# A change to a kernel

A Trainium2 kernel in raw Bass. Each change is traced through the code before it is run; then its result is given, and at the end why.

## The inputs

From the reference program:

~~~python
kernel_name = 'mk_xattn_ffn_d4_seqx_r8_81a8c9'
~~~

The reference program's inputs, by name, type and shape:

~~~text
x: float32 [8, 128, 512]
ctx_4096: float32 [8, 128, 512]
itok_BxS2_0_2047: int32 [8, 128]
mask_1x1xSxS2_ff0: float32 [1, 1, 128, 128]
L0_xattn_Wq: float32 [512, 512]
L0_xattn_Wk: float32 [512, 128]
L0_xattn_Wv: float32 [512, 128]
L0_xattn_Wo: float32 [512, 512]
L0_ffn_gate_t: int32 [1792, 512]
L0_ffn_up_t: int32 [1792, 512]
L0_ffn_down_t: int32 [512, 1792]
L0_ffn_gate_s: float32 [1792]
L0_ffn_up_s: float32 [1792]
L0_ffn_down_s: float32 [512]
L1_xattn_Wq: float32 [512, 4096]
L1_xattn_Wk: float32 [512, 1024]
L1_xattn_Wv: float32 [512, 1024]
L1_xattn_Wo: float32 [4096, 512]
L1_xattn_q_norm_w: float32 [128]
L1_xattn_k_norm_w: float32 [128]
L1_ffn_router_w: float32 [8, 512]
L1_ffn_router_b: float32 [8]
L1_ffn_A: float32 [8, 16, 512]
L1_ffn_Bm: float32 [8, 512, 16]
L2_xattn_Wq: float32 [512, 512]
L2_xattn_Wk: float32 [512, 128]
L2_xattn_Wv: float32 [512, 128]
L2_xattn_Wo: float32 [512, 512]
L2_ffn_W_gate: float32 [512, 8]
L2_ffn_b_gate: float32 [8]
L2_ffn_W_e: float32 [8, 512, 512]
L2_ffn_b_e: float32 [8, 512]
L3_xattn_q_proj_w: float32 [4096, 512]
L3_xattn_k_proj_w: float32 [1024, 512]
L3_xattn_v_proj_w: float32 [1024, 512]
L3_xattn_o_proj_w: float32 [512, 4096]
L3_xattn_q_norm_w: float32 [128]
L3_xattn_k_norm_w: float32 [128]
L3_ffn_base_w: float32 [512, 512]
L3_ffn_base_b: float32 [512]
L3_ffn_A: float32 [64, 512]
L3_ffn_B: float32 [16, 512, 64]
L3_ffn_router_w: float32 [16, 512]
~~~

## The kernel

This version passes the check below. Parts that the changes do not touch are left out, as marked.

~~~python
from contextlib import ExitStack
import numpy as np
import concourse.bass as bass
from concourse import mybir
F32 = mybir.dt.float32
F16 = mybir.dt.float16
BF16 = mybir.dt.bfloat16
I32 = mybir.dt.int32
U32 = mybir.dt.uint32
ALU = mybir.AluOpType
ACT = mybir.ActivationFunctionType
AXX = mybir.AxisListType.X
P = 128
B = 8
S = 128
T = B * S
D = 512
DC = D // P
G = 8
HPG = 4
ND = 16
# ... lines 22 to 28 left out
UNSCALE = 1.0 / WSCALE
# ... lines 30 to 81 left out
ITEMS = weight_items()
# ... lines 83 to 90 left out
    for k, at in zip(items, (8, 24, 58)):
# ... lines 92 to 113 left out
def build(nc, ins, out):
    ctx = ExitStack()
    with ctx:
        def sb(name, shape, dt):
            return ctx.enter_context(nc.sbuf_tensor(name, [P] + shape, dt))
        def sem(name):
            return ctx.enter_context(nc.semaphore(name))
# ... lines 121 to 136 left out
        qn = sb("qn", [D], F32)
# ... lines 138 to 165 left out
        cosw, sinw = sb("cosw", [B, ND], F32), sb("sinw", [B, ND], F32)
        inv_total_n = sb("inv_total_n", [2, 16], F32)
        negmax_n = sb("negmax_n", [32], F32)
        hid = sb("hid", [2, D], F32)
        hid_flat = hid[:, :, :].rearrange("p a b -> p (a b)")
# ... lines 171 to 176 stand in the diff
        max_rows = bd_flat[:, 2048:3072].bitcast(BF16).rearrange("p (a b) -> p a b", a=2)
        q_parts = hid_flat[:, :].bitcast(F16)
        k_parts = squares[:, 0:256].bitcast(F16)
        q_part_slots, k_part_slots = (t.rearrange("p (c m s d) -> p s m c d", m=2, s=4, d=ND) for t in (q_parts, k_parts))
        def v_heads(t):
            return t[:, :, 0:G * (ND + 1)].rearrange("p v (g d) -> p v g d", g=G)
# ... lines 183 to 207 left out
        def q_bank(p):
            return bank[S0 if p in (1, 3) else Q]
        def quad(q):
            return bank[q][:, :].rearrange("p (b c) -> p b c", b=4)
# ... lines 212 to 218 stand in the diff
            return bank[q][:, :].bitcast(F16)
        def c(name):
            a, b = COLS[name]
            return const[:, a:b]
        ident = c("ident")
        def landed(k, p):
            src = raw[:, k % 2, 0:ITEMS[k][2]]
            if not ITEMS[k][5] and ITEMS[k][0] != "w_ffn0d":
                src = src.bitcast(I32)
            return src[:, piece_of(k, p)], WSCALE if ITEMS[k][5] else 1.0
# ... lines 229 to 231 left out
        x_loaded, const_loaded, expert_b_loaded, pos_loaded, wgate2_loaded = (
            sem(n) for n in ("x_loaded", "const_loaded", "expert_b_loaded", "pos_loaded", "wgate2_loaded"))
        ctx_loaded = [sem(f"ctx_loaded{i}") for i in range(2)]
        raw_loaded = [sem(f"raw_loaded{i}") for i in range(2)]
        hi_split, split_done = sem("hi_split"), sem("split_done")
        ctx_hi_split, ctx_split, wgate2_split = sem("ctx_hi_split"), sem("ctx_split"), sem("wgate2_split")
        qkv_used, out_used = sem("qkv_used"), sem("out_used")
        w_comb_ready = sem("w_comb_ready")
        ln_stats = sem("ln_stats")
        ln_aggr, ln_est, ln_act, ln_newton, ln_norm, ln_T, ln_hi, ln_lo = (
            sem(n) for n in ("ln_aggr", "ln_est", "ln_act", "ln_newton", "ln_norm", "ln_T", "ln_hi", "ln_lo"))
        (w_kvproj, w_qproj, w_kT, w_sums, w_scores, w_probsT, w_attn, w_out) = (
            sem("w_" + n) for n in ("kvproj", "qproj", "kT", "sums", "scores", "probsT", "attn", "outp"))
        w_sqlo = sem("w_sqlo")
        (w_exp, w_sqq, w_log, w_rms0, w_vhi, w_phi, w_qhi, w_khi, w_ohi) = (
            sem("w_" + n) for n in ("exp", "sqq", "log", "rms0", "vhi", "phi", "qhi", "khi", "ohi"))
        (w_masked, w_rowmax, w_max, w_inv, w_pnorm, w_meank, w_meanq, w_newton, w_vlo, w_plo, w_qlo, w_klo, w_olo, w_y) = (
            sem("w_" + n) for n in ("masked", "rowmax", "max", "inv", "pnorm", "meank", "meanq", "newton", "vlo", "plo",
                                    "qlo", "klo", "olo", "y"))
        (nb_projq, nb_proj, nb_turn_a, nb_turn_b, nb_turn_k, nb_maxT, nb_oT, nb_out) = (
            sem("nb_" + n) for n in ("projq", "proj", "turn_a", "turn_b", "turn_k", "maxT", "oT", "outp"))
# ... lines 253 to 263 stand in the diff
        f0_split_hi = sem("f0_split_hi")
        rt_z, rt_copy, rt_step, rt_exp, rt_done = (sem("rt_" + n) for n in ("z", "copy", "step", "exp", "done"))
        mx_mixed, mx_T, mx_hi, mx_lo, mx_y, mx_add, base_b_added = (
            sem("mx_" + n) for n in ("mixed", "T", "hi", "lo", "y", "add", "base_b_added"))
        e_y, e_tmp, e_relu, e_add = (sem("e_" + n) for n in ("y", "tmp", "relu", "add"))
        stored = sem("stored")
# ... lines 270 to 296 left out
        def _(pool):
            def ones(n):
                pool.memset(vn_hi[:, :, :, ND], 1.0)
                pool.memset(vn_lo[:, :, :, ND], 0.0)
                pool.memset(bd_flat[:, 0:2048], 0.0)
                pool.wait_ge(ln_T, (4 * n + 1) * B)
                for m in range(2):
# ... lines 304 to 322 stand in the diff
                if j >= 4:
                    pool.wait_ge(ng_attn, J - 3)
                p32, hi, lo = p_ring(j)
# ... lines 326 to 341 stand in the diff
            pool.tensor_copy(chunk_rows[:, :, :], c("max_chunk").unsqueeze(2).broadcast_to([P, G, P]))
            pool.memset(max_parts[:, :], 0.0)
            pool.wait_ge(ctx_split, 2)
            ones(0)
# ... lines 346 to 350 left out
            pool.tensor_tensor(wgate2_lo[:, :], wgate2[:, :], wgate2_hi[:, :], ALU.subtract).then_inc(wgate2_split, 1)
# ... lines 352 to 354 left out
            for b in range(B):
                pool.wait_ge(ln_norm, 7 * B + b + 1)
                pool.tensor_tensor(x[:, b, :], x[:, b, :], c("base_b"), ALU.add).then_inc(base_b_added, 1)
        @block.tensor
        def _(pe):
# ... lines 360 to 369 left out
            def normed(n, early=None):
                for b in range(B):
# ... lines 372 to 374 left out
                    if b == 3 and n in (1, 5):
                        pe.wait_ge(nb_on, 2 * (n // 4 + 1) * B - 1)
# ... lines 377 to 387 left out
            def narrow(n, name):
# ... lines 389 to 393 left out
                def proj_q(b, half):
                    if half == 0:
                        pe.wait_ge(ln_lo, 2 * n * 2 * B + b + 1)
                        if b:
                            pe.wait_ge(nb_kst, n * B + b)
                    mm = passes(bank[Q][:, :], [(xnT_hi[:, k, tok(b)], xnT_lo[:, k, tok(b)], wqh[:, k, :], wql[:, k, :])
                                                for k in (2 * half, 2 * half + 1)], start=half == 0, stop=half == 1)
                    if half == 1:
# ... lines 402 to 429 stand in the diff
                        mm = pe.transpose(halves16(Q)[:, ch * P:(ch + 1) * P],
                                          k_parts[:, ch * P:(ch + 1) * P], ident_16[:, :])
                    mm.then_inc(nb_turn_k, 1)
                def scores(b, e):
                    BB = n * B + b
                    J = BB * G + e
                    if e == 0:
                        pe.wait_ge(nb_kst, BB + 1)
# ... lines 438 to 449 stand in the diff
                        mm = pe.matmul(s_bank(b, e)[:, i * 256:(i + 1) * 256], qst[:, b % 2, at:at + P],
# ... lines 451 to 457 stand in the diff
                    if g == 0:
                        pe.wait_ge(nb_max_rows, n * B + b + 1)
                    if j >= 2:
                        pe.wait_ge(ng_exp, n * UNITS + j - 1)
                    m, ch = divmod(g, 4)
                    to = bank[PT0 + j % 2][:, :]
                    pe.matmul(to, kst[:, b % 2, ch, m, :], qst[:, b % 2, ch * 512:(ch + 1) * 512], start=True, stop=False)
                    pe.matmul(to, chunk_rows[:, g, :], max_rows[:, b % 2, :], start=False, stop=True).then_inc(ng_turned, 1)
                def attend(j):
                    b, g = divmod(j, G)
                    BB = n * B + b
                    pe.wait_ge(ng_plo, n * UNITS + j + 1)
                    if g == 0:
                        pe.wait_ge(nb_vlo, BB + 1)
                        if b == 0:
                            pe.wait_ge(n_consts, n + 1)
# ... lines 474 to 476 left out
                    if g == 4 and b >= 1:
                        pe.wait_ge(nb_on, 2 * BB - 1)
                    p32, hi, lo = p_ring(j)
                    vh, vl = vn_hi[:, b % 4, g, :], vn_lo[:, b % 4, g, :]
                    for h in range(HPG):
                        at = (g % 4 * HPG + h) * (ND + 1)
# ... lines 483 to 485 left out
                def out_T(b):
                    pe.wait_ge(nb_on, 2 * (n * B + b) + 2)
# ... lines 488 to 490 left out
                def out_proj(b, half):
                    if half == 0:
                        pe.wait_ge(nb_olo, n * B + b + 1)
                        if b == 0:
                            weights("w_out" + name, 0)
                    wh = wo_hi[:, slot_o, :].rearrange("p (c n) -> p c n", c=DC)
                    wl = wo_lo[:, slot_o, :].rearrange("p (c n) -> p c n", c=DC)
                    mm = passes(o_bank(2 * b + 1)[:, :], [(oT_hi[:, k * P:(k + 1) * P], oT_lo[:, k * P:(k + 1) * P],
                                                           wh[:, k, :], wl[:, k, :]) for k in (2 * half, 2 * half + 1)],
                                start=half == 0, stop=half == 1)
                    if half == 1:
                        mm.then_inc(nb_out, 1)
                    if half == 1 and b == B - 1:
                        pe.wait_ge(nb_out, (n + 1) * B)
                        pe.sem_inc(out_used, 1)
                def early(b):
                    if b == 3:
                        weights("w_qkv" + name, 0)
                    if b in (3, 4):
                        proj_q(0, b - 3)
                    if b == 5 and n == 1:
                        proj_kv(0)
                if n == 0:
                    normed(0)
                    for b in (3, 4):
                        early(b)
                    pe.wait_ge(ctx_split, 2)
# ... lines 518 to 552 stand in the diff
                    slot = ITEMS[NUMBER["w_ffn0", j]][4] % 2
                    if v % 4 == 0 and parts[0] == 0:
                        weights("w_ffn0", j)
                    if v >= 2:
# ... lines 557 to 597 left out
            def wide(n, ln, name, tiles):
                par_a, par_o = ITEMS[NUMBER["w_qkv" + name, 0]][4] % 2, ITEMS[NUMBER["w_out" + name, 0]][4] % 2
                width = tiles * S
                def scores(U, s):
                    pe.wait_ge(w_klo, U + 1)
                    if s >= 1:
                        pe.wait_ge(w_exp, U)
                    half, b = s // 4 % 2, s % 4
                    for h in range(HPG):
                        bk, at = divmod(h * width, 512)
                        q = slice(h * 512 + b * S, h * 512 + (b + 1) * S)
                        mm = passes(bank[S0 + bk][:, at:at + width],
                                    [(qh_hi[:, half, q], qh_lo[:, half, q], kT_hi[:, 0:width], kT_lo[:, 0:width])])
                    mm.then_inc(w_scores, 1)
# ... lines 612 to 630 left out
                def project_q(i, U, s, parts=(0, 1)):
                    p = s + 5
                    half, h, sl = p // 4 % 2, p % 4, (par_a + p // B) % 2
# ... lines 634 to 670 left out
                def out_proj(U, s, i, half):
                    early = 2 if tiles == 2 else 3
                    r = (s - 1) % 16
                    sl = (par_o + r // B) % 2
                    if half == 0:
                        if r % B == 0:
                            pe.wait_ge(split_done, i * 4 + (NUMBER["w_out" + name, (s - 1) // B] + 1))
                        pe.wait_ge(w_olo, U)
                        if s >= 2:
                            pe.wait_ge(w_y, U - 1)
                    wh = wo_hi[:, sl, :].rearrange("p (c n) -> p c n", c=DC)
                    wl = wo_lo[:, sl, :].rearrange("p (c n) -> p c n", c=DC)
                    mm = passes(bank[Y][:, :], [(oT_hi[:, h * S:(h + 1) * S], oT_lo[:, h * S:(h + 1) * S],
                                                 wh[:, h, :], wl[:, h, :]) for h in (range(0, early), range(early, HPG))[half]],
                                start=half == 0, stop=half == 1)
                    if half == 1:
                        mm.then_inc(w_out, 1)
# ... lines 688 to 745 left out
            def turn_mixed(n, b, chunks):
# ... lines 747 to 749 left out
                for k in range(chunks):
                    at = bank[b % 2 if n == 0 else k // 4]
# ... lines 752 to 841 left out
        def _(act):
            def high(k, p, i=0):
# ... lines 844 to 851 left out
                src, scale = landed(k, p)
                act.activation(split_to(k, p)[0], src, ACT.Copy, scale=scale).then_inc(hi_split, 1)
# ... lines 854 to 859 left out
            def norm_root(n):
                inverse_roots(n, 0)
                for b in range(B):
                    if b == 2:
                        inverse_roots(n, 1)
                    act.wait_ge(ln_T, n * B + b + 1)
                    act.activation(xnT_hi[:, :, b * S:(b + 1) * S],
                                   bank[4 + b % 4][:, :].rearrange("p (c t) -> p c t", c=DC), ACT.Copy).then_inc(ln_hi, 1)
            def narrow(n, rope):
# ... lines 869 to 875 stand in the diff
                    else:
                        act.wait_ge(nb_projq, BB + 1)
                        src, scale = bank[Q][:, :], 0.25 * UNSCALE
# ... lines 879 to 888 stand in the diff
                    else:
                        src, scale = bank[KV][:, 0:P], UNSCALE
                    for slot in (0, 1):
                        op = act.activation(k_part_slots[:, slot], src.rearrange("p (m c d) -> p m c d", m=2, d=ND), ACT.Copy,
                                            scale=scale)
                    op.then_inc(nb_khi, 1)
                def v_part(b):
                    BB = n * B + b
                    act.wait_ge(nb_proj, BB + 1)
                    if rope:
                        act.wait_ge(nb_rope_k, b + 1)
                    if b >= 4:
                        act.wait_ge(ng_attn, (BB - 3) * G)
                    act.activation(vn_hi[:, b % 4, :, 0:ND], bank[KV][:, P:2 * P].rearrange("p (g d) -> p g d", d=ND), ACT.Copy,
                                   scale=UNSCALE).then_inc(nb_vhi, 1)
                def q_rows(b):
                    BB = n * B + b
                    act.wait_ge(nb_turn_a, BB + 1)
# ... lines 907 to 922 stand in the diff
                    if j >= 4:
                        act.wait_ge(ng_plo, J - 3)
                        act.wait_ge(ng_attn, J - 3)
                    p32, hi, lo = p_ring(j)
                    act.activation(p32, bank[PT0 + j % 2][:, :], ACT.Exp)
                    act.activation(hi, bank[PT0 + j % 2][:, :], ACT.Exp).then_inc(ng_exp, 1)
                def out_hi(b):
                    act.wait_ge(nb_oT, n * B + b + 1)
# ... lines 931 to 964 stand in the diff
                for v in range(4 * FP):
                    j, ch = v // 4, v // 2 % 2
                    act.wait_ge(f0_gu, v + 1)
# ... lines 968 to 974 left out
            def wide(n, tiles):
                width = tiles * S
                nr = 4 + tiles
                def step(i, s):
# ... lines 979 to 982 left out
                    def soft():
                        if 0 <= s < UNITS:
# ... lines 985 to 987 left out
                            for h in range(HPG):
                                bk, at = divmod(h * width, 512)
                                if tiles == 2:
                                    src, scale = bank[S0 + bk][:, at:at + width], rms_r[:, ring + h, s % 4:s % 4 + 1]
                                else:
                                    src, scale = masked[:, h * S:(h + 1) * S], 1.0
# ... lines 994 to 996 left out
                    def keys():
                        if has_k:
# ... lines 999 to 1007 left out
                            act.activation(v_hi[:, (s + 1) % 4, 0:width].rearrange("p (j s) -> p j s", j=tiles), kv[:, :, P:2 * P],
                                           ACT.Copy, scale=UNSCALE).then_inc(w_vhi, 1)
# ... lines 1010 to 1019 left out
                    def out_hi():
                        if 1 <= s <= UNITS:
# ... lines 1022 to 1024 left out
                            act.activation(oT_hi[:, :], bank[O][:, :], ACT.Copy).then_inc(w_ohi, 1)
# ... lines 1026 to 1079 left out
            def mix(n, chunks):
                for b in range(B):
# ... lines 1082 to 1084 left out
                    for k in range(0, chunks, 4):
                        w = min(4, chunks - k) * P
                        src = bank[b % 2 if n == 0 else k // 4]
# ... lines 1088 to 1129 left out
        def _(dve):
            def low(k, p, i=0):
                dve.wait_ge(hi_split, i * 4 * PIECES + (PIECES * k + p + 1))
                src, scale = landed(k, p)
# ... lines 1134 to 1137 left out
            def scale_down(j):
                k = NUMBER["w_ffn0d", j]
                dve.wait_ge(raw_loaded[k % 2], 16 * (k // 2 + 1))
                src = raw[:, k % 2, 0:1024].rearrange("p (c n) -> p c n", c=2)
                dve.scalar_tensor_tensor(src, src.bitcast(I32), WSCALE, c("down_s").unsqueeze(1).broadcast_to([P, 2, D]),
                                         ALU.mult, ALU.mult).then_inc(down_scaled, 1)
            def newton(x_, r0, t, r, done, at):
# ... lines 1145 to 1148 left out
                dve.scalar_tensor_tensor(r, t, 1.5, r0, ALU.add, ALU.mult).then_inc(done, 1)
# ... lines 1150 to 1152 left out
            def variances(n, g):
# ... lines 1154 to 1158 left out
                dve.tensor_scalar(ln_a[:, lo:hi], mv[:, lo:hi, 1], NORM_EPS, None, ALU.add).then_inc(ln_est, 1)
# ... lines 1160 to 1174 left out
            def low_part(n, b):
                dve.wait_ge(ln_hi, n * B + b + 1)
                dve.tensor_tensor(xnT_lo[:, :, b * S:(b + 1) * S], bank[4 + b % 4][:, :].rearrange("p (c t) -> p c t", c=DC),
                                  xnT_hi[:, :, b * S:(b + 1) * S], ALU.subtract).then_inc(ln_lo, 1)
# ... lines 1179 to 1193 left out
            def rope_tables():
# ... lines 1195 to 1213 left out
                link(dve.tensor_scalar(angle[:, :, 0, :], angle[:, :, 0, :], float(np.pi / 2), None, ALU.add))
# ... lines 1215 to 1222 left out
            def narrow(n, rope):
                def heads(ap, h):
                    return ap.rearrange("p (h d) -> p h d", h=h)
                def q_part(b):
                    BB = n * B + b
                    if rope:
                        cs, sn = cosw[:, b, :].unsqueeze(1), sinw[:, b, :].unsqueeze(1)
                        dve.wait_ge(nb_projq, BB + 1)
                        if b:
                            dve.wait_ge(nb_qn, b)
                        products(heads(bank[Q][:, :], 32), heads(rope_a, 32), heads(rope_b, 32), cs, sn, 32, nb_rope_q)
# ... lines 1234 to 1240 stand in the diff
                        op.then_inc(nb_qlo, 1)
                def products(s3, a3, b3, cs, sn, h, done):
                    dve.tensor_tensor(a3, s3, cs.broadcast_to([P, h, ND]), ALU.mult)
                    dve.tensor_tensor(b3[:, :, 0:8], s3[:, :, 8:16], sn[:, :, 0:8].broadcast_to([P, h, 8]), ALU.mult)
                    dve.tensor_tensor(b3[:, :, 8:16], s3[:, :, 0:8], sn[:, :, 8:16].broadcast_to([P, h, 8]),
                                      ALU.mult).then_inc(done, 1)
                def kv_part(b):
                    BB = n * B + b
                    if rope:
                        cs, sn = cosw[:, b, :].unsqueeze(1), sinw[:, b, :].unsqueeze(1)
                        dve.wait_ge(nb_proj, BB + 1)
                        if b:
                            dve.wait_ge(nb_kn, b)
                        products(heads(bank[KV][:, 0:P], G), heads(ropek_a[:, :], G), heads(ropek_b[:, :], G), cs, sn, G, nb_rope_k)
                    dve.wait_ge(nb_vhi, BB + 1)
                    if not rope:
                        dve.wait_ge(nb_khi, BB + 1)
# ... lines 1258 to 1263 stand in the diff
                        op.then_inc(nb_klo, 1)
                def q_rows(b):
                    BB = n * B + b
                    dve.wait_ge(nb_turn_b, BB + 1)
                    if b >= 2:
                        dve.wait_ge(ng_turned, (BB - 1) * G)
                    dve.tensor_copy(qst[:, b % 2, 1024:2048], halves16(KV)[:, :]).then_inc(nb_qst_b, 1)
                def row_max(b, g):
# ... lines 1272 to 1293 stand in the diff
                    if b >= 2:
                        dve.wait_ge(ng_turned, (BB - 1) * G)
                    dve.tensor_tensor(max_rows[:, b % 2, :].rearrange("p (h t) -> p h t", h=HPG),
                                      bank[S0][:, :].bitcast(BF16)[:, 0:P].unsqueeze(1).broadcast_to([P, HPG, P]),
                                      c("max_head").unsqueeze(2).broadcast_to([P, HPG, P]), ALU.mult).then_inc(nb_max_rows, 1)
                def normalise(b, half):
                    BB = n * B + b
                    t = 2 * BB + half
                    dve.wait_ge(ng_attn, BB * G + 4 * half + 4)
                    o = o_bank(2 * b + half)[:, 0:16 * (ND + 1)].rearrange("p (h d) -> p h d", h=16)
                    dve.reciprocal(inv_total_n[:, half, :], o[:, :, ND]).then_inc(nb_inv, 1)
                    dve.wait_ge(nb_inv, t + 1)
                    if BB:
                        dve.wait_ge(nb_oT, BB)
                    dve.tensor_tensor(heads(on[:, half * 256:(half + 1) * 256], 16), o[:, :, 0:ND],
                                      inv_total_n[:, half, :].unsqueeze(2).broadcast_to([P, 16, ND]), ALU.mult).then_inc(nb_on, 1)
                def out_lo(b):
                    dve.wait_ge(nb_ohi, n * B + b + 1)
                    dve.tensor_tensor(oT_lo[:, :], o_bank(2 * b + 1)[:, :], oT_hi[:, :], ALU.subtract).then_inc(nb_olo, 1)
                def add(b):
                    BB = n * B + b
                    dve.wait_ge(nb_out, BB + 1)
                    dve.scalar_tensor_tensor(x[:, b, :], o_bank(2 * b + 1)[:, :], UNSCALE, x[:, b, :], ALU.mult,
                                             ALU.add).then_inc(nb_y, 1)
# ... lines 1318 to 1347 stand in the diff
                    if g == 4 and b == B:
                        add(b - 1)
                    for k, pc in narrow_pieces(n, j - 1):
                        low(k, pc)
                dve.wait_ge(nb_y, (n + 1) * B)
            def ffn0():
                def hidden(v):
# ... lines 1355 to 1364 left out
                    where = slice(hf * 512, (hf + 1) * 512)
                    dve.tensor_copy(hid_hi[:, j % 2, ch, where], hid[:, v % 2, :]).then_inc(f0_split_hi, 1)
                    dve.wait_ge(f0_split_hi, v + 1)
                    dve.tensor_tensor(hid_lo[:, j % 2, ch, where], hid[:, v % 2, :], hid_hi[:, j % 2, ch, where],
                                      ALU.subtract).then_inc(f0_split, 1)
                def add(r):
                    b = r % B
                    dve.wait_ge(f0_y, r + 1)
                    if r >= B:
                        dve.wait_ge(f0_add, r - B + 1)
                    dve.scalar_tensor_tensor(x[:, b, :], bank[4 + r % 4][:, :], UNSCALE, x[:, b, :], ALU.mult,
                                             ALU.add).then_inc(f0_add, 1)
# ... lines 1377 to 1393 left out
            def wide(n, tiles, eps):
                width = tiles * S
                nr = 4 + tiles
                def step(i, s):
# ... lines 1398 to 1424 left out
                    def add():
                        if 2 <= s <= UNITS + 1:
                            dve.wait_ge(w_out, U - 1)
                            b = (s - 2) % B
                            dve.scalar_tensor_tensor(x[:, b, :], bank[Y][:, :], UNSCALE, x[:, b, :], ALU.mult,
                                                     ALU.add).then_inc(w_y, 1)
                    def normalise():
                        if 0 <= s < UNITS:
                            dve.wait_ge(w_exp, U + 1)
                            dve.reciprocal(inv_total[:, par, :], total[:, par, :]).then_inc(w_inv, 1)
                            dve.wait_ge(w_inv, U + 1)
                            for h in range(HPG):
                                pr = probs[:, par, h * width:(h + 1) * width]
                                op = dve.tensor_scalar(pr, pr, inv_total[:, par, h:h + 1], None, ALU.mult)
                            op.then_inc(w_pnorm, 1)
# ... lines 1440 to 1563 left out
            def mix(n, E, R, scale):
# ... lines 1565 to 1577 left out
                def mixed_low(b):
                    dve.wait_ge(mx_hi, n * B + b + 1)
                    hi, lo = mixT(n, b)
                    for k in range(0, chunks, 4):
                        w = min(4, chunks - k) * P
                        src = bank[b % 2 if n == 0 else k // 4]
                        op = dve.tensor_tensor(lo[:, k * P:k * P + w], src[:, 0:w], hi[:, k * P:k * P + w], ALU.subtract)
                    op.then_inc(mx_lo, 1)
                def add(b):
                    if n == 1:
                        dve.wait_ge(base_b_added, b + 1)
                    dve.wait_ge(mx_y, n * B + b + 1)
                    y = bank[2 + (b % 2 if n == 0 else b % 6)][:, :]
                    dve.scalar_tensor_tensor(x[:, b, :], y, scale, x[:, b, :], ALU.mult, ALU.add).then_inc(mx_add, 1)
# ... lines 1592 to 1734 left out
~~~

## The check

Each version is built for the chip and then run in the instruction-level simulator with its race detector on. The run must end, and the outputs must be finite and agree with the reference within bounds. A version can fail by a data race, a semaphore race, a deadlock, NaN or inf, wrong values, a read of memory that it has not written, or a refusal by the build. The simulator fills memory that was never written with NaN and refuses most reads of bytes that still belong to an earlier tile. The race detector takes semaphore waits and drains, with what follows from them, as order. Queue order serves between TensorE's matmuls and transposes, except in the row-tile case below; on another engine it does not order a compute instruction's write after an earlier compute instruction's read, whatever the distance. It also counts as data races, when nothing orders them, two engines on one PSUM bank and 32-partition quadrant, reads included; two matmuls from different row tiles of one tiling mode into one bank and quadrant; and two Pool instructions in which different Q7 cores both read or both write the same 16 partitions, the cores being counted from each operand's start partition. A wait on an engine's compute instruction covers its earlier compute instructions. Most reads of SBUF or PSUM bytes last written under another tensor's name are refused, padding included.

## Change 1, to the kernel above

~~~diff
--- before.py
+++ after.py
@@ -171,6 +171,7 @@
         ident_16, ident_b = sb("ident_16", [P], F16), sb("ident_b", [P], BF16)
         chunk_rows = sb("chunk_rows", [G, P], BF16)
         max_parts = sb("max_parts", [P], BF16)
+        max_slots = max_parts[:, :].rearrange("p (m z h t) -> p z t m h", m=2, z=2, t=2)[:, 0]
         qst = bd_hi
         bd_flat = bd_lo[:, :, :].rearrange("p a b -> p (a b)")
         kst = bd_flat[:, 0:2048].rearrange("p (a c m t) -> p a c m t", a=2, c=4, m=2)
@@ -212,7 +213,7 @@
         bank = [ctx.enter_context(nc.psum_tensor(f"bank{i}", [P, 512], F32)) for i in range(8)]
         Q, KV, S0, S1, PT0, PT1, O, Y = range(8)
         def s_bank(b, g):
-            return bank[(S0, PT0, PT1)[g % 3] if b == 0 else S0]
+            return bank[(S0, KV, PT0, PT1)[g % 4] if b == 0 else (S0, KV)[g % 2]]
         def o_bank(t):
             return bank[(S1, O, Y)[t % 3]]
         def halves16(q):
@@ -253,11 +254,12 @@
         (ng_scores, ng_turned, ng_attn) = (sem("ng_" + n) for n in ("scores", "turned", "attn"))
         (nb_vhi, nb_qhi, nb_khi, nb_qst_a, nb_kst, nb_ohi, ng_exp) = (
             sem(n) for n in ("nb_vhi", "nb_qhi", "nb_khi", "nb_qst_a", "nb_kst", "nb_ohi", "ng_exp"))
-        (nb_vlo, nb_rope_q, nb_rope_k, nb_qlo, nb_klo, nb_qst_b, nb_max_hi, nb_max_parts, nb_max_rows, nb_inv, nb_on, nb_olo,
+        (nb_vlo, nb_rope_q, nb_rope_k, nb_qlo, nb_klo, nb_qst_b, nb_max_hi, nb_max_lo, nb_max_rows, nb_inv, nb_on, nb_olo,
          nb_y, ng_max) = (
-            sem(n) for n in ("nb_vlo", "nb_rope_q", "nb_rope_k", "nb_qlo", "nb_klo", "nb_qst_b", "nb_max_hi", "nb_max_parts",
+            sem(n) for n in ("nb_vlo", "nb_rope_q", "nb_rope_k", "nb_qlo", "nb_klo", "nb_qst_b", "nb_max_hi", "nb_max_lo",
                              "nb_max_rows", "nb_inv", "nb_on", "nb_olo", "nb_y", "ng_max"))
-        n_consts, nb_qn, nb_kn, nb_parts, ng_plo = (sem(n) for n in ("n_consts", "nb_qn", "nb_kn", "nb_parts", "ng_plo"))
+        n_consts, nb_qn, nb_kn, nb_qparts, nb_kparts, ng_plo = (
+            sem(n) for n in ("n_consts", "nb_qn", "nb_kn", "nb_qparts", "nb_kparts", "ng_plo"))
         angles, sines = sem("angles"), sem("sines")
         f0_gu, f0_y, f0_silu, f0_hid, f0_split, down_scaled, f0_add = (
             sem("f0_" + n) for n in ("gu", "y", "silu", "hid", "split", "down_scaled", "add"))
@@ -304,19 +306,29 @@
                     pool.memset(k_part_slots[:, 3, m], 0.0)
                     op = pool.memset(q_part_slots[:, 3, m], 0.0)
                 op.then_inc(n_consts, 1)
-            def roped(b):
+            def roped_q(b):
                 pool.wait_ge(nb_rope_q, b + 1)
                 if b:
-                    pool.wait_ge(nb_parts, b)
+                    pool.wait_ge(nb_qparts, b)
                 pool.tensor_tensor(qn[:, :], rope_a, rope_b, ALU.add).then_inc(nb_qn, 1)
+            def roped_k(b):
                 pool.wait_ge(nb_rope_k, b + 1)
+                if b:
+                    pool.wait_ge(nb_kparts, b)
                 pool.tensor_tensor(kn[:, 0:P], ropek_a[:, :], ropek_b[:, :], ALU.add).then_inc(nb_kn, 1)
-            def parts_lo(b):
+            def q_lo(b):
+                pool.wait_ge(nb_qhi, b + 1)
+                pool.tensor_tensor(q_part_slots[:, 1], qn[:, :].rearrange("p (m c d) -> p m c d", m=2, d=ND),
+                                   q_part_slots[:, 0], ALU.subtract).then_inc(nb_qparts, 1)
+            def k_lo(b):
                 pool.wait_ge(nb_khi, b + 1)
-                pool.tensor_tensor(q_part_slots[:, 1], qn[:, :].rearrange("p (m c d) -> p m c d", m=2, d=ND),
-                                   q_part_slots[:, 0], ALU.subtract)
                 pool.tensor_tensor(k_part_slots[:, 2], kn[:, 0:P].rearrange("p (m c d) -> p m c d", m=2, d=ND),
-                                   k_part_slots[:, 0], ALU.subtract).then_inc(nb_parts, 1)
+                                   k_part_slots[:, 0], ALU.subtract).then_inc(nb_kparts, 1)
+            def max_lo(n, b):
+                BB = n * B + b
+                pool.wait_ge(nb_max_hi, BB + 1)
+                pool.tensor_tensor(max_slots[:, 1], negmax_n[:, :].rearrange("p (m h) -> p m h", m=2), max_slots[:, 0],
+                                   ALU.subtract).then_inc(nb_max_lo, 1)
             def probs_lo(n, j):
                 J = n * UNITS + j
                 pool.wait_ge(ng_exp, J + 1)
@@ -326,16 +338,25 @@
                 pool.tensor_tensor(lo, p32, hi, ALU.subtract).then_inc(ng_plo, 1)
             def narrow(n, rope):
                 if rope:
-                    roped(0)
-                    parts_lo(0)
+                    roped_q(0)
+                    q_lo(0)
+                    roped_k(0)
+                    k_lo(0)
                 for j in range(-G, UNITS):
                     b, g = divmod(j, G)
-                    if rope and g == 7 and b + 2 < B:
-                        parts_lo(b + 2)
+                    f, p = b + 1, b + 2
+                    if rope and g == 1 and 1 <= f < B:
+                        roped_k(f)
+                    if g == 7 and f < B:
+                        max_lo(n, f)
                     if j >= 0:
                         probs_lo(n, j)
-                    if rope and g == 6 and b + 2 < B:
-                        roped(b + 2)
+                    if rope and g == 1 and 1 <= f < B:
+                        k_lo(f)
+                    if rope and g == 6 and p < B:
+                        roped_q(p)
+                    if rope and g == 7 and p < B:
+                        q_lo(p)
             pool.wait_ge(const_loaded, 16)
             pool.tensor_copy(ident_16[:, :], ident)
             pool.tensor_copy(ident_b[:, :], ident)
@@ -402,28 +423,32 @@
                         mm.then_inc(nb_projq, 1)
                 def proj_kv(b):
                     if b:
-                        pe.wait_ge(nb_qst_b, n * B + b)
+                        pe.wait_ge(ng_max, (n * B + b) * G)
                     mm = passes(bank[KV][:, 0:256], [(ctxT_hi[:, k, tok(b)], ctxT_lo[:, k, tok(b)], wkh[:, k, :],
                                                       wkl[:, k, :]) for k in range(DC)])
                     mm.then_inc(nb_proj, 1)
                     if b == B - 1:
                         pe.wait_ge(nb_proj, (n + 1) * B)
                         pe.sem_inc(qkv_used, 1)
-                def turn_q(b):
+                def turn_q(b, half):
                     BB = n * B + b
-                    if n == 0:
-                        pe.wait_ge(nb_parts, b + 1)
+                    if half == 0:
+                        if n == 0:
+                            pe.wait_ge(nb_qparts, b + 1)
+                        else:
+                            pe.wait_ge(nb_qlo, b + 1)
+                        if b == 0:
+                            pe.wait_ge(n_consts, n + 1)
                     else:
-                        pe.wait_ge(nb_klo, b + 1)
-                    if b == 0:
-                        pe.wait_ge(n_consts, n + 1)
-                    pe.wait_ge(nb_vlo, BB + 1)
-                    for t in range(16):
-                        mm = pe.transpose(halves16(Q if t < 8 else KV)[:, t % 8 * P:(t % 8 + 1) * P],
-                                          q_parts[:, t * P:(t + 1) * P], ident_16[:, :])
-                        if t == 7:
-                            mm.then_inc(nb_turn_a, 1)
-                    mm.then_inc(nb_turn_b, 1)
+                        if n == 0:
+                            pe.wait_ge(nb_kparts, b + 1)
+                        else:
+                            pe.wait_ge(nb_klo, b + 1)
+                        pe.wait_ge(nb_vlo, BB + 1)
+                    for t in range(8):
+                        at = (8 * half + t) * P
+                        mm = pe.transpose(halves16((Q, KV)[half])[:, t * P:(t + 1) * P], q_parts[:, at:at + P], ident_16[:, :])
+                    mm.then_inc((nb_turn_a, nb_turn_b)[half], 1)
                 def turn_k(b):
                     pe.wait_ge(nb_qst_a, n * B + b + 1)
                     for ch in range(4):
@@ -438,12 +463,12 @@
                         pe.wait_ge(nb_qst_b, BB + 1)
                         if b:
                             pe.wait_ge(nb_max_rows, BB)
-                    if b == 0 and e == 1:
+                    if b == 0 and e == 2:
                         pe.wait_ge(ln_lo, 4 * n * B + 6)
-                    if b == 0 and e >= 3:
-                        pe.wait_ge(ng_max, J - 2)
+                    if b == 0 and e >= 4:
+                        pe.wait_ge(ng_max, J - 3)
                     elif b:
-                        pe.wait_ge(ng_max, J)
+                        pe.wait_ge(ng_max, J - 1)
                     ch, two = divmod(e, 2)
                     for i in range(2):
                         at = (ch * HPG + 2 * two + i) * P
@@ -451,7 +476,7 @@
                                        kst[:, b % 2, ch].rearrange("p m t -> p (m t)"), start=True, stop=True)
                     mm.then_inc(ng_scores, 1)
                 def turn_max(b):
-                    pe.wait_ge(nb_max_parts, n * B + b + 1)
+                    pe.wait_ge(nb_max_lo, n * B + b + 1)
                     pe.transpose(bank[S0][:, :].bitcast(BF16)[:, 0:P], max_parts[:, :], ident_b[:, :]).then_inc(nb_maxT, 1)
                 def turned_scores(j):
                     b, g = divmod(j, G)
@@ -518,35 +543,37 @@
                     proj_kv(0)
                 else:
                     normed(4, early)
+                first = (0, 0, 0, 0, 0, 3, 6, 8)
                 for j in range(-G, UNITS + 4):
                     b, g = divmod(j, G)
                     f, p = b + 1, b + 2
-                    if 2 <= g <= 5 and f < B:
-                        scores(f, 2 * g - 4)
                     if 0 <= j < UNITS:
                         turned_scores(j)
+                    if 4 <= g <= 6 and f < B:
+                        scores(f, first[g])
                     if 2 <= j <= UNITS + 1:
                         attend(j - 2)
-                    if g == 0 and b >= 2:
-                        out_proj(b - 2, 1)
-                    if g == 0 and f < B:
-                        turn_q(f)
+                    if 4 <= g <= 6 and f < B:
+                        scores(f, first[g] + 1)
+                    if g == 0 and 1 <= f < B:
+                        proj_kv(f)
                     if g == 1 and f < B:
+                        turn_q(f, 0)
+                    if g == 2 and f < B:
+                        turn_q(f, 1)
                         turn_k(f)
                     if g == (3 if b < B else 2) and b >= 1:
                         out_T(b - 1)
-                    if g in (3, 4) and p < B:
-                        proj_q(p, g - 3)
-                    if g == 5 and p < B:
-                        proj_kv(p)
-                    if g == (7 if b < B else 3) and b >= 1:
-                        out_proj(b - 1, 0)
+                    if g in (4, 5) and p < B:
+                        proj_q(p, g - 4)
+                    if g in (4, 5) and f < B:
+                        scores(f, first[g] + 2)
+                    if g == 7 and f < B:
+                        turn_max(f)
+                    if b >= 1 and g in ((6, 7) if b < B else (3,)):
+                        out_proj(b - 1, 0 if b == B else g - 6)
                         if b == B:
                             out_proj(b - 1, 1)
-                    if 2 <= g <= 5 and f < B:
-                        scores(f, 2 * g - 3)
-                    if g == 6 and f < B:
-                        turn_max(f)
             def ffn0():
                 def gate_up(v, parts=(0, 1)):
                     j, ch, hf = v // 4, v // 2 % 2, v % 2
@@ -869,7 +896,7 @@
                 def q_part(b):
                     BB = n * B + b
                     if b:
-                        act.wait_ge(nb_turn_k, BB)
+                        act.wait_ge(nb_turn_b, BB)
                     if rope:
                         act.wait_ge(nb_qn, b + 1)
                         src, scale = qn[:, :], 1.0
@@ -879,10 +906,11 @@
                     for slot in (0, 2):
                         op = act.activation(q_part_slots[:, slot], src.rearrange("p (m c d) -> p m c d", m=2, d=ND), ACT.Copy,
                                             scale=scale)
-                    if not rope:
-                        op.then_inc(nb_qhi, 1)
+                    op.then_inc(nb_qhi, 1)
                 def k_part(b):
                     BB = n * B + b
+                    if b:
+                        act.wait_ge(nb_turn_k, BB)
                     if rope:
                         act.wait_ge(nb_kn, b + 1)
                         src, scale = kn[:, 0:P], 1.0
@@ -907,16 +935,13 @@
                     if b >= 2:
                         act.wait_ge(ng_turned, (BB - 1) * G)
                     act.activation(qst[:, b % 2, 0:1024], halves16(Q)[:, :], ACT.Copy).then_inc(nb_qst_a, 1)
-                def k_rows(b):
+                def max_hi(b):
                     BB = n * B + b
-                    act.wait_ge(nb_turn_k, BB + 1)
-                    if b == 0:
-                        act.wait_ge(n_consts, n + 1)
-                    for m in range(2):
-                        half = slice(m * 64, (m + 1) * 64)
-                        op = act.activation(kst[half, b % 2, :, m, :], halves16(Q)[half, 0:512].rearrange("p (c t) -> p c t", c=4),
-                                            ACT.Copy)
-                    op.then_inc(nb_kst, 1)
+                    act.wait_ge(ng_max, (BB + 1) * G)
+                    if BB:
+                        act.wait_ge(nb_maxT, BB)
+                    src = negmax_n[:, :].rearrange("p (m h) -> p m h", m=2)
+                    act.activation(max_slots[:, 0], src, ACT.Copy).then_inc(nb_max_hi, 1)
                 def soft(j):
                     J = n * UNITS + j
                     act.wait_ge(ng_turned, J + 1)
@@ -931,34 +956,25 @@
                     if b:
                         act.wait_ge(nb_out, n * B + b)
                     act.activation(oT_hi[:, :], o_bank(2 * b + 1)[:, :], ACT.Copy).then_inc(nb_ohi, 1)
-                if rope:
-                    v_part(0)
-                    q_part(0)
-                    k_part(0)
-                else:
-                    q_part(0)
-                    v_part(0)
-                    k_part(0)
+                q_part(0)
+                v_part(0)
+                k_part(0)
                 for j in range(-G, UNITS + 4):
                     b, g = divmod(j, G)
                     f, p = b + 1, b + 2
-                    if g == 7 and rope and p < B:
-                        q_part(p)
-                        k_part(p)
+                    if g == 7 and f < B:
+                        max_hi(f)
                     if 0 <= j < UNITS:
                         soft(j)
-                    if g == 0 and f < B:
+                    if g == 1 and 1 <= f < B:
+                        v_part(f)
+                        k_part(f)
+                    if g == 2 and f < B:
                         q_rows(f)
-                    if g == 1 and f < B:
-                        k_rows(f)
                     if g == (4 if b < B else 3) and b >= 1:
                         out_hi(b - 1)
-                    if g == 5 and not rope and p < B:
+                    if g == (7 if rope else 6) and p < B:
                         q_part(p)
-                    if g == 6 and p < B:
-                        v_part(p)
-                        if not rope:
-                            k_part(p)
                     for k, pc in narrow_pieces(n, j):
                         high(k, pc)
             def ffn0():
@@ -1234,7 +1250,7 @@
                     else:
                         dve.wait_ge(nb_qhi, b + 1)
                         if b:
-                            dve.wait_ge(nb_turn_k, BB)
+                            dve.wait_ge(nb_turn_b, BB)
                         for m in range(2):
                             op = dve.scalar_tensor_tensor(q_part_slots[:, 1, m], heads(bank[Q][:, m * 256:(m + 1) * 256], 16),
                                                           0.25 * UNSCALE, q_part_slots[:, 0, m], ALU.mult, ALU.subtract)
@@ -1258,6 +1274,8 @@
                     dve.scalar_tensor_tensor(vn_lo[:, b % 4, :, 0:ND], heads(bank[KV][:, P:2 * P], G), UNSCALE,
                                              vn_hi[:, b % 4, :, 0:ND], ALU.mult, ALU.subtract).then_inc(nb_vlo, 1)
                     if not rope:
+                        if b:
+                            dve.wait_ge(nb_turn_k, BB)
                         for m in range(2):
                             op = dve.scalar_tensor_tensor(k_part_slots[:, 2, m], heads(bank[KV][:, m * 64:(m + 1) * 64], 4), UNSCALE,
                                                           k_part_slots[:, 0, m], ALU.mult, ALU.subtract)
@@ -1272,22 +1290,23 @@
                     BB = n * B + b
                     dve.wait_ge(ng_scores, BB * G + g + 1)
                     if g == 0 and BB:
-                        dve.wait_ge(nb_max_parts, BB)
+                        dve.wait_ge(nb_max_lo, BB)
                     ch, two = divmod(g, 2)
                     at = ch * HPG + 2 * two
                     dve.tensor_reduce(negmax_n[:, :].rearrange("p (m h) -> p h m", m=2)[:, at:at + 2, :],
                                       s_bank(b, g)[:, :].rearrange("p (i m t) -> p i m t", i=2, m=2), AXX, ALU.max,
                                       negate=True).then_inc(ng_max, 1)
-                def max_split(b):
+                def k_rows(b):
                     BB = n * B + b
-                    dve.wait_ge(ng_max, (BB + 1) * G)
-                    if BB:
-                        dve.wait_ge(nb_maxT, BB)
-                    src = negmax_n[:, :].rearrange("p (m h) -> p m h", m=2)
-                    to = max_parts[:, :].rearrange("p (m z h t) -> p t z m h", m=2, z=2, t=2)
-                    dve.tensor_copy(to[:, 0, 0], src).then_inc(nb_max_hi, 1)
-                    dve.wait_ge(nb_max_hi, BB + 1)
-                    dve.tensor_tensor(to[:, 1, 0], src, to[:, 0, 0], ALU.subtract).then_inc(nb_max_parts, 1)
+                    dve.wait_ge(nb_turn_k, BB + 1)
+                    if b == 0:
+                        dve.wait_ge(n_consts, n + 1)
+                    if b >= 2:
+                        dve.wait_ge(ng_turned, (BB - 1) * G)
+                    for m in range(2):
+                        half = slice(m * 64, (m + 1) * 64)
+                        op = dve.tensor_copy(kst[half, b % 2, :, m, :], halves16(Q)[half, 0:512].rearrange("p (c t) -> p c t", c=4))
+                    op.then_inc(nb_kst, 1)
                 def spread_max(b):
                     BB = n * B + b
                     dve.wait_ge(nb_maxT, BB + 1)
@@ -1318,30 +1337,30 @@
                     tile_stats(b, nb_y, BB + 1)
                 q_part(0)
                 kv_part(0)
+                first = (0, 0, 0, 0, 0, 3, 6, 8)
                 for j in range(-G, UNITS + 5):
                     b, g = divmod(j, G)
                     f, p = b + 1, b + 2
-                    if g == 0 and f < B:
-                        q_rows(f)
-                    if g == 1 and b >= 2:
-                        add(b - 2)
-                    if 2 <= g <= 5 and f < B:
-                        row_max(f, 2 * g - 4)
+                    if g == 1 and 1 <= f < B:
+                        kv_part(f)
                     if g == 2 and b >= 1:
                         normalise(b - 1, 1)
+                    if g == 3 and f < B:
+                        q_rows(f)
+                        k_rows(f)
                     if g == (4 if b < B else 3) and b >= 1:
                         out_lo(b - 1)
-                    if 2 <= g <= 5 and f < B:
-                        row_max(f, 2 * g - 3)
-                    if g == 5 and p < B:
+                    if 4 <= g <= 6 and f < B:
+                        for e in range(first[g], first[g + 1]):
+                            row_max(f, e)
+                    if g == 6 and p < B:
                         q_part(p)
-                    if g == 6 and f < B:
-                        max_split(f)
+                    if g == 7 and 0 <= b < B:
+                        normalise(b, 0)
+                    if g == 7 and f < B:
                         spread_max(f)
-                    if g == 6 and p < B:
-                        kv_part(p)
-                    if g == 6 and 0 <= b < B:
-                        normalise(b, 0)
+                    if g == 0 and b >= 2:
+                        add(b - 2)
                     if j == UNITS + 2:
                         variances(4 * n + 1, 0)
                         first_tiles(4 * n + 1)
~~~

### Trace

1. Hunks in order.
- `max_slots`: a view of `max_parts`, t=0 and t=1 at z=0.
- `s_bank`: rotation S0, KV, PT0, PT1 for b=0, else S0, KV.
- Semaphores: `nb_max_parts` becomes `nb_max_lo`; `nb_parts` splits into `nb_qparts` and `nb_kparts`.
- Pool: `roped`/`parts_lo` are split by q and k; `max_lo` is added; the schedule changes.
- PE: `proj_kv` waits on `ng_max`; `turn_q` is halved; `scores` waits change (e==2, e>=4, J-1); `turn_max` waits `nb_max_lo`; the schedule changes.
- ACT: `q_part` waits `nb_turn_b` and now always increments `nb_qhi`; `k_part` waits `nb_turn_k`; `max_hi` replaces `k_rows`; the schedule changes.
- DVE: `q_part` waits `nb_turn_b`; `kv_part` waits `nb_turn_k`; `k_rows` replaces `max_split`; the schedule changes.

2. `max_slots`. The pattern "p z t m h" indexed `[:, 0]` leaves (p, t, m, h), so `[:, 0]` and `[:, 1]` are the old `to[:, 0, 0]` and `to[:, 1, 0]`. The size is 2·2·16·2 = 128. Pool's `max_lo` takes SBUF operands only, `negmax_n` and `max_slots`, so it needs no PSUM access, which the Trainium skill's PSUM page denies to GpSimd.

3. Banks in `scores`. For b=0, e=0..3 use S0, KV, PT0, PT1. PT0 and PT1 are LN banks 4 and 5, last holding LN tiles 4 and 5. `pe.wait_ge(ln_lo, 4 * n * B + 6)` at e==2 covers both. At e=4, `ng_max >= J-3` means the max of e=0 is done, so S0 is free. For b=1, e=2 needs `ng_max >= J-1`, which covers e=0 in S0. KV at e=1 was last read by DVE's `q_rows`, and e=0 waits `nb_qst_b` for it. S0 at e=0 waits `nb_max_rows`. These accesses are ordered.

4. Can `proj_kv(f)` overwrite KV under a reader? At g=0, f=1 it waits `ng_max >= 8` in n=0, so all eight row maxima of block 0 are done. The transposes into KV then wait `nb_vlo` and `nb_kparts` or `nb_klo`. DVE's last V read increments `nb_vlo`, and its K read in n=1 increments `nb_klo`. ACT's KV reads precede `nb_vhi` and `nb_khi`, on which DVE waited. KV holds.

5. Stage n=0, b=-1, looked at for a deadlock. DVE `q_part(0)` gives `nb_rope_q`=1, Pool `roped_q(0)` gives `nb_qn`=1, ACT `q_part(0)` gives `nb_qhi`=1, and Pool `q_lo(0)` gives `nb_qparts`=1. DVE `kv_part(0)` gives `nb_rope_k`=1, then ACT `v_part(0)` gives `nb_vhi`=1. Pool `roped_k(0)`, ACT `k_part(0)` and Pool `k_lo(0)` follow. At g=1 PE runs `turn_q(0,0)`. At g=2 it runs `turn_q(0,1)`, and `turn_k(0)` waits for ACT's `q_rows(0)`, which needs only `nb_turn_a`. At g=3 DVE gives `nb_qst_b` and `nb_kst`. At g=4 to 6, eight scores pair with eight row maxima. At g=7 the chain is `max_hi`, `max_lo`, `turn_max`, `spread_max`. No cycle appears.

6. Middle trip, b=0, j=0..2. `proj_kv(1)` runs at g=0. At g=1 ACT does `soft(1)`, `v_part(1)`, `k_part(1)`; Pool does `roped_k(1)`, `probs_lo(1)`, `k_lo(1)`. ACT `k_part(1)` needs `nb_kn`=2, given before Pool reaches `probs_lo(1)`. `probs_lo(1)` needs `ng_exp`=2 from `soft(1)`, which is earlier on ACT. At g=2 PE `turn_q(1,1)` needs `nb_kparts`=2, which that chain gives. The last trip issues `add(6)` at b=8, g=0 and `add(7)` at g=4, so `nb_y` can reach 8 per stage.

7. `k_rows` on DVE. `kst` has two slots; for b=2 the readers of slot 0 are `scores(0)` and `turned_scores` of block 0. The added `ng_turned >= (BB-1)*G` = 8 covers both, being later on PE. Source and output start in the same quadrant, 0 or 64. `proj_q(p)` waits `nb_kst`, so Q is not overwritten early.

8. Max path reuse. `row_max` at g==0 waits `nb_max_lo >= BB`; Pool's read followed ACT's read through `nb_max_hi`. ACT's write of `max_slots[:, 0]` waits `nb_maxT`, after PE's read. Pool's write follows `nb_max_hi`. All of these close.

9. Count of `nb_qhi`. The old ACT code was `if not rope: op.then_inc(nb_qhi, 1)`; the new one is `op.then_inc(nb_qhi, 1)` in every call. Pool waits `nb_qhi >= b + 1` in the roped stage, n=0 (where PE takes `nb_qparts`). That matches: 1 to 8 in n=0. What of the other waiter? In DVE's unroped branch the unchanged line is `dve.wait_ge(nb_qhi, b + 1)`. In n=1 it asks for 1 to 8, but the semaphore is already 8 after n=0, and 9 to 16 in n=1. So every one of these waits is met by old increments. The neighbouring wait on keys uses `BB + 1`, which does count both stages.

10. Does something else order DVE's `q_part(0)` in n=1? Its operations read `bank[Q][:, m * 256:(m + 1) * 256]` and `q_part_slots[:, 0, m]`, then write slot 1. The roped branch waits `nb_projq`, but the unroped branch does not; its only other wait is `if b: dve.wait_ge(nb_turn_b, BB)`, absent for b=0. PE writes bank Q in `proj_q(0, 0)` and `proj_q(0, 1)` from `normed(4, early)` after `ln_lo`, which DVE itself increments. That orders DVE's LN work before PE, not PE before DVE's read. ACT's `q_part(0)` waits `nb_projq >= 9`, reads bank Q and writes slots 0 and 2. Nothing printed orders DVE after either one.

11. For b=1 in n=1, `nb_turn_b >= 9` covers block 0's transposes only. `proj_q(1)` is issued at PE g=4 and g=5, after `turn_q(0, 1)`. DVE's row maxima at g=6 include `row_max(0, 7)`, whose scores PE issues after `proj_q(1, 1)`, so PE's write may be covered there. ACT's read of Q and write of slot 0 at its g=6 remain unordered with DVE. The Trainium skill's PSUM page puts VectorE and ScalarE reads of one bank and quadrant among the collisions, and here slot 0 is also read against an unordered write.

12. Weighing. The n=0 stage closes in the printed lines. In n=1 the stale `nb_qhi` count leaves DVE unordered with ACT on bank Q and on slot 0, and for b=0 with PE's projection as well. Wrong values could follow on some timings, but the missing order exists on every schedule and the detector should meet it first. The forecast is a data race in the unroped stage.

Verdict before the run: it fails with a data race (chance of passing: 4 in 100).

### Result

The version failed with a data race.

~~~text
PsumBankConflict: PSUM bank conflict (core 0): DVE READ(bank0) and the earlier Activation READ(bank0) both use PSUM bank 0, partitions 0-31, and nothing orders them: the earlier instruction is Activation instruction #1468 and engine DVE is only synchronized with Activation instructions through #1466.
Prior Instruction I-18326 : ACT Activation out=[dt.float16@hid_set+32:[[2048, 128], [64, 2], [128, 16], [1, 16]]] in=[dt.float32@bank0_set:[[512, 128], [1, 512]], 0, 0.00390625, 0] func=ActivationFunctionType.Copy  update:S[nb_qhi]++1
Current Instruction I-24279 : DVE TensorScalarPtr wait:S[nb_qhi]>=1 out=[dt.float16@hid_set+16:[[2048, 128], [128, 16], [1, 16]]] in=[dt.float32@bank0_set:[[512, 128], [1, 256]], 0.00390625, dt.float16@hid_set:[[2048, 128], [128, 16], [1, 16]]] op0=AluOpType.mult reverse0=False op1=AluOpType.subtract reverse1=False apply_transpose=False is_tensor_scalar_addr=False is_scalar_tensor_tensor=True is_tensor_tensor_scan=False negate_second_output=False 
~~~

## Trying a fix

Step 9 found this: DVE's `nb_qhi>=1` on I-24279 is `b + 1` at b=0 in n=1, already met by n=0's eight increments, so Activation #1468's bank 0 read is unordered. The unroped wait must count `BB + 1`; Pool's wait runs only in n=0.

~~~diff
--- before.py
+++ after.py
@@ -1249,5 +1249,5 @@
                         products(heads(bank[Q][:, :], 32), heads(rope_a, 32), heads(rope_b, 32), cs, sn, 32, nb_rope_q)
                     else:
-                        dve.wait_ge(nb_qhi, b + 1)
+                        dve.wait_ge(nb_qhi, BB + 1)
                         if b:
                             dve.wait_ge(nb_turn_b, BB)
~~~

In n=1 the wait becomes 9 to 16, one per ACT `q_part`, so DVE follows ACT's read of Q and write of slot 0, and through `nb_projq` the projection. ACT's `q_part(p)` needs only `nb_projq` and `nb_turn_b`, given before DVE's g == 6, so no cycle appears. `nb_qlo` and `nb_klo` count n=1 alone, so their `b + 1` waits are right. A hidden fault later in n=1 is the remaining risk. Chance of passing: 88 in 100.

The patched version passed the check.

The run passes, so counting both stages restores DVE's order after ACT in the unroped stage, and the feared hidden fault did not appear; it was not run on a chip. The patch cures the fault and takes back no part of the change. It gives up only the overlap of DVE's `q_part` with ACT's, which was the race itself. The checks of `nb_qlo` and `nb_klo` agree with the printed lines.

## Why change 1 failed

By the stated check, two engines on one PSUM bank and quadrant need an order, reads included. Before the change only the unroped stage raised `nb_qhi`, so `b + 1` was exact.

A chip could meet the same fault (not run): the Trainium skill's PSUM page says overlapping ScalarE and VectorE reads there raise `PSUM_COLLISION` and can return wrong data. DVE may also read slot 0 before ACT writes it.

The trace in hindsight. The forecast of a data race in the unroped stage was right, and step 9 decided it. Its count of `nb_qhi` over both stages holds.

Steps 10 and 12 are very likely wrong on one point, the missing order after PE's `proj_q` for b=0. DVE's `low_part` for tile 7 likely comes before its `q_part(0)`, since the printed lines of DVE's `narrow` hold no `low_part` and PE needs all of `ln_lo` there. That `low_part` waits `ln_hi`, and ACT's `norm_root` waits `ln_T` before it gives it. PE's transposes of tile 7 follow `early(4)`, which issues `proj_q(0, 1)`, if `normed` calls `early(b)` in trip b (that line is not printed). So DVE is likely ordered after PE's projection, and ACT's `q_part` is what remains unordered.

The failing run settles the ACT and DVE pair on bank `Q`. It does not name the slot 0 race, which is likely from the code. The patched version does not have it, since `BB + 1` waits for ACT's last operation in that call.

To carry over. When a change adds or removes increments of a semaphore, as by making a conditional one unconditional, recount every wait on that semaphore in each stage, including waits on unchanged lines: a per-stage `b + 1` goes stale once an earlier stage also counts.
